# A change to a kernel

A Trainium2 kernel in raw Bass. Each change is traced through the code before it is run; then its result is given, and at the end why.

## The inputs

The reference program's inputs, by name, type and shape:

~~~text
x: float32 [16, 100, 128]
ctx_1024: float32 [16, 1444, 128]
mask_Bx1xSxS2_bf0: bool [16, 1, 100, 1444]
L0_xattn_wq_w: float32 [128, 128]
L0_xattn_wq_b: float32 [128]
L0_xattn_wk_w: float32 [128, 128]
L0_xattn_wk_b: float32 [128]
L0_xattn_wv_w: float32 [128, 128]
L0_xattn_wv_b: float32 [128]
L0_xattn_wo_w: float32 [128, 128]
L0_xattn_wo_b: float32 [128]
L0_xattn_ln_g: float32 [128]
L0_xattn_ln_b: float32 [128]
L0_ffn_router_w: float32 [128, 8]
L0_ffn_router_b: float32 [8]
L0_ffn_w1: float32 [8, 128, 1024]
L0_ffn_w2: float32 [8, 512, 128]
~~~

## The kernel

This version passes the check below. Parts that the changes do not touch are left out, as marked.

~~~python
from contextlib import ExitStack
import concourse.bass as bass
from concourse import mybir
ALU = mybir.AluOpType
ACT = mybir.ActivationFunctionType
AX = mybir.AxisListType.X
F32 = mybir.dt.float32
BF16 = mybir.dt.bfloat16
I32 = mybir.dt.int32
U8 = mybir.dt.uint8
P = 128
LN_EPS = 1e-5
# ... lines 13 to 19 stand in the diff
    def done(self, instruction):
        instruction.then_inc(self.semaphore, 1)
        self.count += 1
    def then(self, count=None):
        self.engine.wait_ge(self.semaphore, self.count if count is None else count)
def build(nc, x, params, ctx_rows, ctx_rest, mask, w1, w2, out):
    B, S, D = out.shape
    S2 = mask.shape[2]
    E, _, F2 = w1.shape
    FF = F2 // 2
    HD = D // HEADS
# ... lines 31 to 40 stand in the diff
    ZW = D + E
    TOKENS = B * S
    FC = FF // P
    MW = S2 // 4
    RING = 8
    RSTD, NMR, GATE, TOKEN = D, D + 1, D + 2, D + 3
# ... lines 47 to 63 stand in the diff
            return stack.enter_context(nc.sbuf_tensor(name, shape, dtype))
        def bank(name):
# ... lines 66 to 75 left out
        before, ones = sb("before", [S, S], BF16), sb("ones", [S, P], BF16)
# ... lines 77 to 97 left out
        masked, nan_or_0 = sb("masked", [S, B]), sb("nan_or_0", [S, B], I32)
# ... lines 99 to 105 left out
        rows = sb("rows", [S, B, ROW])
# ... lines 107 to 114 left out
        e_sum, e_inv = sb("e_sum", [S, GB]), sb("e_inv", [S, GB])
        rank = sb("rank", [S, GB, E])
# ... lines 117 to 123 stand in the diff
        tile_row_i, tile_row = sb("tile_row_i", [P, PT], I32), sb("tile_row", [P, PT])
        row_limit = sb("row_limit", [P, PT])
# ... lines 126 to 141 stand in the diff
        gate_s, actT = sb("gate_s", [P, 2, FF]), sb("actT", [P, 2, FF])
# ... lines 143 to 148 stand in the diff
        bank_x = bank("bank_x")
        w_at = GB * S
# ... lines 151 to 161 left out
        w1_in = [sem(f"w1_in{e}") for e in range(E)]
        w2_in = [sem(f"w2_in{e}") for e in range(E)]
        idle_set, half_set, pool_set = sem("idle_set"), sem("half_set"), sem("pool_set")
        ident_set = sem("ident_set")
        blank_set, blanked = sem("blank_set"), sem("blanked")
# ... lines 167 to 177 left out
        res_ready, o_kept, squared = sem("res_ready"), sem("o_kept"), sem("squared")
        r_rooted, h_counted, h_rooted = sem("r_rooted"), sem("h_counted"), sem("h_rooted")
        below_ready, th_ready, e1_ready = sem("below_ready"), sem("th_ready"), sem("e1_ready")
        mask_seen_all = sem("mask_seen_all")
        choice_ready, rank_done, place_ready = sem("choice_ready"), sem("rank_done"), sem("place_ready")
        early_placed, late_placed = sem("early_placed"), sem("late_placed")
        first_row_ready, table_ready = sem("first_row_ready"), sem("table_ready")
        slot_in = [sem(f"slot_in{n}") for n in range(SLOTS)]
        h2_ready, h2T_done = sem("h2_ready"), sem("h2T_done")
        h2T_kept = sem("h2T_kept")
        a_done, silu_done, g_done, act_ready = sem("a_done"), sem("silu_done"), sem("g_done"), sem("act_ready")
        y_done, out_ready = sem("y_done"), sem("out_ready")
# ... lines 190 to 196 stand in the diff
            return engine.If(all_done < 1)
        def own(h):
            return slice(FIRST[h], FIRST[h] + SIZES[h])
# ... lines 200 to 203 left out
        def pairs_to(h):
            return (FIRST[h] + SIZES[h]) // 2
        group_of = [h for h in range(len(SIZES)) for _ in pairs(h)]
        @block.sync
        def _(sp):
            def load_ctx(b):
                if b >= RING:
                    sp.wait_ge(gram_done, b - RING + 1)
                sp.dma_start(ctx_sb[:, b % RING, :], ctx_rows[b]).then_inc(ctx_in[b % RING], 16)
            def load_mask(g):
                for n in (2 * g, 2 * g + 1):
                    if n >= MASKS:
                        sp.wait_ge(mask_seen_all, 2 * (n - MASKS + 1))
                    sp.dma_start(mask_sb[:, n % MASKS, :],
                                 mask[:, 2 * n:2 * n + 2, :].rearrange("q b k -> q (b k)")).then_inc(mask_in[n % MASKS], 16)
            def load_x(g):
                sp.dma_start(x_sb[:, fours(g), :], x[g].rearrange("q (b d) -> q b d", d=D)).then_inc(x_in[g], 16)
            def load_rest(g):
                sp.wait_ge(rest_zeroed, g + 1)
                sp.dma_start(rest_sb[0:REST, g * GB * CW:(g + 1) * GB * CW], ctx_rest[g]).then_inc(rest_in[g], 16)
            def load_weights(e):
                sp.dma_start(w1_sb[:, e, :], w1[e]).then_inc(w1_in[e], 16)
                sp.dma_start(w2_sb[:, e, :], w2[e]).then_inc(w2_in[e], 16)
# ... lines 227 to 232 left out
            sp.dma_start(par[:, :], params[:, :]).then_inc(par_in, 16)
# ... lines 234 to 261 left out
            load_weights(6)
# ... lines 263 to 287 stand in the diff
            pool.memset(minus_half[:, :], -0.5).then_inc(half_set, 1)
            pool.memset(ident[:, :], 0.0).then_inc(pool_set, 1)
            pool.memset(head_mask[:, :], 1.0).then_inc(pool_set, 1)
            pool.wait_ge(pool_set, 2)
            pool.affine_select(out=ident[:, :], in_=ident[:, :], compare_op=ALU.not_equal, fill=1.0,
                               base=0, pattern=[[-1, P]], channel_multiplier=1).then_inc(ident_set, 1)
            heads = head_mask[:, :].rearrange("p (h d) -> p h d", d=HD)
            pool.affine_select(out=heads, in_=heads, compare_op=ALU.is_ge, fill=0.0, base=0,
                               pattern=[[-HD, HEADS], [0, HD]], channel_multiplier=1).then_inc(pool_set, 1)
            pool.memset(mean_of[:, :], 1.0 / P).then_inc(pool_set, 1)
            pool.wait_ge(pool_set, 4)
            pool.affine_select(out=heads, in_=heads, compare_op=ALU.is_ge, fill=0.0, base=HD - 1,
                               pattern=[[HD, HEADS], [0, HD]], channel_multiplier=-1).then_inc(pool_set, 1)
# ... lines 301 to 308 left out
            pool.memset(before[:, :], 1.0).then_inc(pool_set, 1)
            pool.memset(ones[:, :], 1.0).then_inc(pool_set, 1)
            pool.memset(upto[:, :, :], 1.0).then_inc(pool_set, 1)
            root_x(1)
            pool.wait_ge(pool_set, 8)
            pool.affine_select(out=before[:, :], in_=before[:, :], compare_op=ALU.is_gt, fill=0.0, base=0,
                               pattern=[[1, S]], channel_multiplier=-1).then_inc(pool_set, 1)
            pool.affine_select(out=upto[:, :, :], in_=upto[:, :, :], compare_op=ALU.is_ge, fill=0.0, base=0,
                               pattern=[[1, E], [-1, E]], channel_multiplier=0).then_inc(pool_set, 1)
            root_x(2)
            pool.iota(number_i[:, :], pattern=[[S, B]], base=0, channel_multiplier=1).then_inc(pool_set, 1)
            pool.iota(base_i[:, :], pattern=[[CAP, E]], base=0, channel_multiplier=0).then_inc(pool_set, 1)
# ... lines 321 to 327 stand in the diff
                n = SIZES[h]
                step.done(pool.tensor_scalar(r_var[:, :n], sq_sum[:, :n], 1.0 / D, LN_EPS, ALU.mult, ALU.add))
                step.then()
                pool.tensor_tensor(r_rstd[:, :n], r_var[:, :n], minus_half[:, :n], ALU.pow).then_inc(r_rooted, 1)
            def root_h(h):
# ... lines 333 to 336 left out
                pool.tensor_tensor(rows[:, own(h), RSTD], h_var[:, :n], minus_half[:, :n], ALU.pow).then_inc(h_rooted, 1)
            def place_rows(h, start=0, stop=None):
                pool.wait_ge(place_ready, h + 1)
                if h == 0:
                    pool.wait_ge(blanked, 16)
                for b in range(FIRST[h] + start, FIRST[h] + (SIZES[h] if stop is None else stop)):
                    pool.indirect_dma_start(out=token_rows[0:PLACES, :], in_=rows[:, b, :], in_offset=None,
                                            out_offset=bass.IndirectOffsetOnAxis(ap=place_i[:, b:b + 1], axis=0),
                                            bounds_check=last_place, oob_is_err=False,
# ... lines 346 to 352 stand in the diff
                for n in range(OUTS):
                    pool.wait_ge(out_written[n], 16 * ((tiles - n + OUTS - 1) // OUTS))
            root_r(0)
            root_h(0)
            place_rows(0, 0, 2)
# ... lines 358 to 374 stand in the diff
            all_written(TILES)
            with more_tiles(pool):
                for t in range(TILES, TILES_MAX):
                    scatter(t)
                all_written(TILES_MAX)
        @block.scalar
        def _(act_):
            act_.wait_ge(idle_set, 2)
            act_.activation(unused[:, :], idle[0:S, 0:1], ACT.Silu)
            def blank_tiles():
                act_.wait_ge(blank_set, 1)
                of = token_rows[0:PLACES].rearrange("(e c) n -> e c n", e=E)[:, 0:BLANK * P, :]
                act_.dma_start(of.rearrange("e (p k) n -> p e (k n)", p=P),
                               blank.unsqueeze(1).to_broadcast([P, E, BLANK * ROW])).then_inc(blanked, 16)
# ... lines 389 to 406 left out
            def widen():
                act_.wait_ge(par_in, 16)
                act_.activation(b_wide[:, :], b_col.to_broadcast([P, S]), ACT.Copy)
                act_.activation(bo_wide[:, :], bo_col.to_broadcast([P, S]), ACT.Copy).then_inc(wide_ready, 1)
            def keep_gram(pair):
                h = group_of[pair]
                act_.wait_ge(gram_done, 2 * pair + 2)
                if h > 0:
                    act_.wait_ge(u_done, h)
                    act_.wait_ge(w_done, h)
                j = 2 * pair - FIRST[h]
                act_.activation(gram[:, j:j + 2, :], bank_g[pair % 2][:, 0:2 * CW].rearrange("p (j d) -> p j d", j=2),
                                ACT.Copy).then_inc(gram_kept, 1)
# ... lines 420 to 430 left out
            def outer(h):
                n = SIZES[h]
                act_.wait_ge(w_done, h + 1)
                if h > 0:
                    act_.wait_ge(m_kept, h)
                act_.activation(w4[:, :n], bank_c[:, w_at:w_at + n], ACT.Identity, bias=bk_s2[:, 0:1]).then_inc(w4_ready, 1)
                act_.wait_ge(w4_ready, h + 1)
                for j in range(n):
                    last = act_.activation(w_bv[:, j, :], bv_mask[:, :], ACT.Identity, scale=w4[:, j:j + 1])
                last.then_inc(w_bv_ready, 1)
            def keep_c(h):
                n = SIZES[h]
                act_.wait_ge(c_done, h + 1)
                if h > 0:
                    act_.wait_ge(o_done, pairs_to(h - 1))
                act_.activation(ctxT[:, 0:n * S], bank_c[:, 0:n * S], ACT.Copy).then_inc(c_kept, 1)
            def squares(h):
                if h > 0:
                    act_.wait_ge(r_rooted, h)
                for j in range(SIZES[h]):
                    if j % 2 == 0:
                        act_.wait_ge(res_ready, (FIRST[h] + j) // 2 + 1)
                    last = act_.activation(square[:, j, :], res[:, j, :], ACT.Square, accum_out=sq_sum[:, j:j + 1])
                last.then_inc(squared, 1)
            def see_mask(g):
                if g > 0:
                    act_.wait_ge(mask_seen_all, GB * g)
                for b in range(g * GB, (g + 1) * GB):
                    n = b // 2
                    if b % 2 == 0:
                        act_.wait_ge(mask_in[n % MASKS], 16 * (n // MASKS + 1))
                    words = mask_sb[:, n % MASKS, (b % 2) * S2:(b % 2 + 1) * S2].bitcast(I32)
                    act_.activation(mask_seen[:, b % GB, :], words, ACT.Copy,
                                    accum_out=masked[:, b:b + 1]).then_inc(mask_seen_all, 1)
            def exponents(h):
                act_.wait_ge(below_ready, h + 1)
                n = SIZES[h]
                act_.activation(th[:, :n, :], below[:, :n, :], ACT.Tanh, scale=0.5).then_inc(th_ready, 1)
                act_.wait_ge(th_ready, h + 1)
                act_.activation(e1[:, :n, :], th[:, :n, :], ACT.Identity, bias=1.0, scale=-1.0).then_inc(e1_ready, 1)
            def normalise(t):
                act_.wait_ge(slot_in[t % SLOTS], 16 * (t // SLOTS + 1))
                if t >= 2:
                    act_.wait_ge(h2T_done, t - 1)
                s = t % SLOTS
                act_.activation(h2[:, t % 2, :], slots[:, s, 0:D], ACT.Identity, bias=slots[:, s, NMR:NMR + 1],
                                scale=slots[:, s, RSTD:RSTD + 1]).then_inc(h2_ready, 1)
            def keep_h2T(t):
                act_.wait_ge(h2T_done, t + 1)
                if t >= 2:
                    act_.wait_ge(g_done, t - 1)
                act_.activation(h2T[:, t % 2, :], ps_h2T, ACT.Copy).then_inc(h2T_kept, 1)
            def silu(t):
                act_.wait_ge(a_done, t + 1)
                if t >= 2:
                    act_.wait_ge(act_ready, t - 1)
                act_.activation(gate_s[:, t % 2, :], bank_g[0][:, :], ACT.Silu).then_inc(silu_done, 1)
# ... lines 488 to 513 left out
            outer(1)
            exponents(0)
            see_mask(1)
            keep_c(1)
# ... lines 518 to 542 stand in the diff
            normalise(2)
            silu(1)
# ... lines 545 to 552 stand in the diff
                    keep_h2T(t + 1)
                if t + 2 < E:
# ... lines 555 to 572 stand in the diff
                for t in range(start, stop):
                    silu(t)
# ... lines 575 to 586 stand in the diff
            v.memset(idle[:, 0:256], 0.0).then_inc(idle_set, 1)
# ... lines 588 to 594 stand in the diff
                step.done(v.memset(digit[:, :, n, :], float(8 ** n)))
            def over(a):
                return a.unsqueeze(2).to_broadcast([S, a.shape[1], E])
            def for_all(a, n):
                return a.unsqueeze(1).to_broadcast([a.shape[0], n, a.shape[1]])
# ... lines 600 to 607 left out
            def shift_x(g):
                v.wait_ge(x_rooted, g + 1)
                v.wait_ge(x_counted, g + 1)
                v.scalar_tensor_tensor(out=x_nb[:, fours(g)], in0=x_mv[:, fours(g), 0], scalar=-1.0, in1=x_rstd[:, fours(g)],
                                       op0=ALU.mult, op1=ALU.mult).then_inc(x_nb_ready, 1)
# ... lines 613 to 619 left out
            v.tensor_scalar(bq_dk[:, :], bq_col, 1.0 / DK, None, ALU.mult).then_inc(consts_ready, 1)
# ... lines 621 to 625 left out
            v.tensor_scalar(rg[:, :], rwC[:, :], g_col, None, ALU.mult).then_inc(rg_ready, 1)
# ... lines 627 to 632 left out
            v.tensor_tensor(rr[:, E:2 * E], rg[:, :], ps_mean_g, ALU.subtract).then_inc(rr_ready, 1)
            v.wait_ge(pool_set, 5)
            v.tensor_tensor(bv_mask[:, :], bv_rows, head_mask[:, :], ALU.mult).then_inc(consts_ready, 1)
# ... lines 636 to 645 left out
            def take_parts(g):
# ... lines 647 to 649 left out
                v.tensor_tensor(part_b[:, fours(g), :], parts[:, :, E:2 * E], for_all(row_consts[:, E:2 * E], GB),
                                ALU.add).then_inc(part_kept, 1)
# ... lines 652 to 657 left out
            def take_u(h):
                n = SIZES[h]
                v.wait_ge(u_done, h + 1)
                v.wait_ge(s_bk_ready, pairs_to(h))
                if h > 0:
                    v.wait_ge(m_done, h)
                v.tensor_tensor(u_sb[:, :n, :], bank_u[:, 0:n * D].rearrange("p (j d) -> p j d", j=n), s_bk[:, :n, :],
                                ALU.add).then_inc(u_kept, 1)
            def take_m(h):
                n = SIZES[h]
                v.wait_ge(m_done, h + 1)
                if h > 0:
                    v.wait_ge(c_done, h)
                step.done(v.tensor_tensor(m_sb[:, :n, :], bank_m[:, 0:n * D].rearrange("p (j d) -> p j d", j=n),
                                          for_all(head_mask[:, :], n), ALU.mult))
                v.wait_ge(w_bv_ready, h + 1)
                step.then()
                v.tensor_tensor(m_sb[:, :n, :], m_sb[:, :n, :], w_bv[:, :n, :], ALU.add).then_inc(m_kept, 1)
            def take_o(h):
# ... lines 677 to 679 left out
                for pair in pairs(h):
                    v.wait_ge(o_done, pair + 1)
                    batches = slice(2 * pair, 2 * pair + 2)
                    of = slice(2 * pair - FIRST[h], 2 * pair - FIRST[h] + 2)
                    bank_ = last_o if h == LAST else bank_o[pair - FIRST[h] // 2]
                    rows_of = bank_[0:S, 0:2 * ZW].rearrange("q (j n) -> q j n", j=2)
                    v.tensor_tensor(res[:, of, :], rows_of[:, :, 0:D], xln[:, batches, :], ALU.add).then_inc(res_ready, 1)
                    v.tensor_tensor(z1[:, of, :], rows_of[:, :, D:ZW], part_b[:, batches, :], ALU.add).then_inc(o_kept, 1)
                v.wait_ge(res_ready, pairs_to(h))
                step.done(v.tensor_tensor(res_g[:, :n, :], res[:, :n, :], for_all(g_rows[0:S], n), ALU.mult))
            def take_x1(h):
# ... lines 691 to 693 left out
                v.wait_ge(o_kept, pairs_to(h))
# ... lines 695 to 711 left out
            def choose(h):
# ... lines 713 to 726 left out
                v.tensor_tensor(below[:, :n, :], logit[:, :n, :], over(best[:, :n]), ALU.subtract).then_inc(below_ready, 1)
                v.wait_ge(below_ready, h + 1)
                step.done(v.scalar_tensor_tensor(out=score[:, :n, :], in0=below[:, :n, :], scalar=0.0, in1=first_w[:, :n, :],
                                                 op0=ALU.is_ge, op1=ALU.mult))
                step.then()
# ... lines 732 to 738 stand in the diff
                step.done(v.tensor_tensor(rank[:, :n, :], ps_rank[:, 0:n * E].rearrange("p (j e) -> p j e", j=n),
# ... lines 740 to 747 stand in the diff
                                                 op0=ALU.add, op1=ALU.mult))
                step.done(v.tensor_tensor(next_free[:, :], next_free[:, :], ps_count, ALU.add))
                step.then()
                step.done(v.tensor_reduce(e_sum[:, :n], e3[:, :n, :], AX, ALU.add))
                step.then()
                step.done(v.reciprocal(e_inv[:, :n], e_sum[:, :n]))
                step.then()
                step.done(v.tensor_tensor(rows[:, own(h), GATE], e_inv[:, :n], nan_or_0[:, own(h)].bitcast(F32), ALU.add))
                step.then()
# ... lines 757 to 769 stand in the diff
                step.done(v.tensor_scalar(late_i[:, :], late_rows[:, :], float(P - 1), None, ALU.add))
# ... lines 771 to 787 stand in the diff
                                              jumps[:, n, 0:E - 1].unsqueeze(1).to_broadcast([P, PT, E - 1]), ALU.mult))
                step.then()
                step.done(v.tensor_reduce(moved[:, :, :], jumped[:, :, :, :], AX, ALU.add))
# ... lines 791 to 812 stand in the diff
                if t >= 2:
                    v.wait_ge(y_done, t - 1)
                v.tensor_tensor(actT[:, t % 2, :], gate_s[:, t % 2, :], bank_g[1][:, :], ALU.mult).then_inc(act_ready, 1)
            def finish(t):
                v.wait_ge(y_done, t + 1)
# ... lines 818 to 823 stand in the diff
            take_parts(1)
            take_u(0)
            prepare(0)
            take_m(0)
            take_parts(2)
            prepare(1)
            take_parts(3)
# ... lines 831 to 895 stand in the diff
            with more_tiles(v):
                for t in range(TILES, TILES_MAX):
                    name_rows(t)
                    product(t)
# ... lines 900 to 903 left out
        def _(pe):
# ... lines 905 to 907 left out
            def gram_of(b, start=0, stop=FULL + 1):
# ... lines 909 to 947 left out
            def router_mean():
                pe.wait_ge(par_in, 16)
                pe.wait_ge(pool_set, 5)
# ... lines 951 to 960 left out
            def u_of(h):
                n = SIZES[h]
                pe.wait_ge(gram_kept, pairs_to(h))
# ... lines 964 to 980 left out
            def c_of(h):
                pe.wait_ge(m_kept, h + 1)
                pe.wait_ge(q_kept, (FIRST[h] + SIZES[h] + GB - 1) // GB)
# ... lines 984 to 990 left out
            def o_of(h):
# ... lines 992 to 996 left out
                else:
                    pe.wait_ge(o_kept, pairs_to(h - 1))
# ... lines 999 to 1005 left out
            def ranks_of(h):
                size = SIZES[h]
                pe.wait_ge(choice_ready, h + 1)
                if h == 0:
                    pe.wait_ge(pool_set, 10)
# ... lines 1011 to 1014 left out
                for j in range(size - 1):
                    n = size - 1 - j
                    pe.matmul(ps_rank[:, (j + 1) * E:size * E].rearrange("q (n e) -> q n e", n=n), ones[:, 0:S],
                              choice[:, j:j + 1, :].to_broadcast([S, n, E]), start=False, stop=(n == 1))
                for j in range(size):
                    last = pe.matmul(ps_count, ones[:, :], choice[:, j, :], start=(j == 0), stop=(j == size - 1))
                last.then_inc(rank_done, 1)
# ... lines 1022 to 1028 stand in the diff
            def up(t, part):
                if t >= 1:
                    pe.wait_ge(*((silu_done, t) if part == 0 else (act_ready, t)))
# ... lines 1032 to 1038 stand in the diff
                    last = pe.matmul(bank_g[part][:, c * P:(c + 1) * P], w1_sb[:, t % E, at:at + P], h2T[:, t % 2, :],
                                     start=True, stop=True)
                last.then_inc((a_done, g_done)[part], 1)
            def down(t, expert):
# ... lines 1043 to 1048 stand in the diff
                for c in range(FC):
                    last = pe.matmul(ps_y[t % 2], actT[:, t % 2, c * P:(c + 1) * P], w2_of[:, c * D:(c + 1) * D],
                                     start=(c == 0), stop=(c == FC - 1))
                last.then_inc(y_done, 1)
# ... lines 1053 to 1086 left out
            gram_of(6)
            gram_of(7)
            gram_of(8, 0, 4)
            u_of(1)
# ... lines 1091 to 1129 stand in the diff
            m_of(4)
            up(1, 0)
            h2T_of(2)
            up(1, 1)
# ... lines 1134 to 1136 left out
            def tile(t, stop, expert_of):
                up(t, 0)
                if t + 1 < stop:
# ... lines 1140 to 1166 stand in the diff
                h2T_of(TILES)
                for t in range(TILES, TILES_MAX):
                    up(t, 0)
                    if t + 1 < TILES_MAX:
# ... lines 1171 to 1175 left out
def kernel(**inputs):
# ... lines 1177 to 1183 left out
    B, S2, D = ctx.shape
    E, FF, _ = w2.shape
    full = S2 // P
    rows = np.ones((B, P, full, D + 1), np.float32)
# ... lines 1188 to 1204 left out
        args.append(nc.dram_tensor(name, a.shape, mybir.dt.from_np(a.dtype), kind="ExternalInput").ap())
# ... lines 1206 to 1208 left out
~~~

## The check

Each version is built for the chip and then run in the instruction-level simulator with its race detector on. The run must end, and the outputs must be finite and agree with the reference within bounds. A version can fail by a data race, a semaphore race, a deadlock, NaN or inf, wrong values, a read of memory that it has not written, or a refusal by the build. The simulator fills memory that was never written with NaN and refuses most reads of bytes that still belong to an earlier tile.

## Change 1, to the kernel above

~~~diff
--- before.py
+++ after.py
@@ -13,7 +13,7 @@
 HEADS = 16
 DK = 2.828125
 NAN_BITS = 2143289344.0
-SKIP = 1000000.0
+SKIP = 1000000
 class Steps:
     def __init__(self, engine, semaphore):
         self.engine, self.semaphore, self.count = engine, semaphore, 0
@@ -31,10 +31,10 @@
     assert D == P and HD == 8 and FF % P == 0 and S2 % 4 == 0
     GB = 4
     NG = B // GB
-    SIZES = (4, 4, 2, 4, 2)
+    SIZES = (4, 4, 4, 2, 2)
     FIRST = tuple(sum(SIZES[:h]) for h in range(len(SIZES)))
     LAST = len(SIZES) - 1
-    EARLY = 3
+    EARLY = 2
     FULL = S2 // P
     REST = S2 - FULL * P
     CW = D + 1
@@ -47,17 +47,18 @@
     ROW = D + 4
     CAP = P + (TOKENS + P - 1) // P * P
     PLACES = E * CAP
-    LATE_MAX = (TOKENS - P + E * (P - 1)) // P
-    LATE = E + 2
+    FIXED = 2 * E
+    EXTRA_MAX = (TOKENS - P - 1) // P
+    EXTRA = 2
     PACK = 8
-    WORDS = (LATE_MAX + PACK - 1) // PACK
+    WORDS = (EXTRA_MAX + PACK - 1) // PACK
     PT = WORDS * PACK
-    SLOTS, OUTS = 8, 8
+    SLOTS, OUTS = FIXED, 8
     AHEAD = 2
     BLANK = 3
     MASKS = 4
-    assert E <= 8 and LATE < LATE_MAX and sum(SIZES) == B and max(SIZES) == GB
-    token_rows = nc.dram_tensor("token_rows", (PLACES + LATE_MAX * P, ROW), F32, kind="Internal").ap()
+    assert E <= 8 and EXTRA < EXTRA_MAX and sum(SIZES) == B and max(SIZES) == GB
+    token_rows = nc.dram_tensor("token_rows", (PLACES, ROW), F32, kind="Internal").ap()
     out_rows = out.rearrange("b s d -> (b s) d")
     with ExitStack() as stack:
         def sb(name, shape, dtype=F32):
@@ -117,7 +118,6 @@
         place_i = sb("place_i", [S, B], I32)
         base_i, base = sb("base_i", [P, E], I32), sb("base", [P, E])
         next_free, closed = sb("next_free", [P, E]), sb("closed", [P, E])
-        filled = sb("filled", [P, E])
         number_i = sb("number_i", [S, B], I32)
         lane_i, lane = sb("lane_i", [P, 1], I32), sb("lane", [P, 1])
         tile_no_i, tile_no = sb("tile_no_i", [P, PT], I32), sb("tile_no", [P, PT])
@@ -126,16 +126,16 @@
         upto = sb("upto", [P, E, E])
         digit = sb("digit", [P, WORDS, PACK, E - 1])
         late_i, late_tiles_i = sb("late_i", [P, E], I32), sb("late_tiles_i", [P, E], I32)
-        late_fe, late_upto = sb("late_fe", [P, E, E]), sb("late_upto", [P, E])
+        extras, late_fe, late_upto = sb("extras", [P, E]), sb("late_fe", [P, E, E]), sb("late_upto", [P, E])
         jumps = sb("jumps", [P, 2, E])
         late_rows = sb("late_rows", [P, E])
         past = sb("past", [P, PT, E - 1])
         packed = sb("packed", [P, PT, E - 1])
         jumped, moved = sb("jumped", [P, PT, 2, E - 1]), sb("moved", [P, PT, 2])
         experts_f, experts_i = sb("experts_f", [P, WORDS]), sb("experts_i", [P, WORDS + 1], I32)
-        first_row_i = sb("first_row_i", [P, PT], I32)
-        unfilled = sb("unfilled", [P, E + PT])
-        token = sb("token", [P, E + PT], I32)
+        first_row, first_row_i, last_row = sb("first_row", [P, PT]), sb("first_row_i", [P, PT], I32), sb("last_row", [P, 1])
+        unfilled = sb("unfilled", [P, PT])
+        token = sb("token", [P, PT], I32)
         slots = sb("slots", [P, SLOTS, ROW])
         h2 = sb("h2", [P, 2, D])
         h2T = sb("h2T", [P, 2, P])
@@ -143,6 +143,7 @@
         out_sb = sb("out_sb", [P, OUTS, D])
         unused = sb("unused", [S, 1])
         blank = slots[:, 0:BLANK, :].rearrange("p k n -> p (k n)")
+        row_token, slot_words = rows[:, :, TOKEN].bitcast(I32), slots[:, :, :].bitcast(I32)
         bank_g = [bank("bank_g0"), bank("bank_g1")]
         bank_u, bank_m, bank_c = bank("bank_u"), bank("bank_m"), bank("bank_c")
         bank_o = [bank("bank_o0"), bank("bank_o1")]
@@ -190,7 +191,7 @@
         out_written = [sem(f"out_written{n}") for n in range(OUTS)]
         dve, pool_step = sem("dve_step"), sem("pool_step")
         block = stack.enter_context(nc.Block())
-        TILES, TILES_MAX = E + LATE, E + LATE_MAX
+        TILES, TILES_MAX = FIXED + EXTRA, FIXED + EXTRA_MAX
         def more_tiles(engine):
             engine.wait_ge(table_ready, 1)
             all_done = engine.value_load(experts_i[0:1, WORDS:WORDS + 1], min_val=0, max_val=1)
@@ -263,25 +264,24 @@
             load_weights(7)
             def load_tile(t, first):
                 if t >= SLOTS:
-                    sp.wait_ge(out_ready, t - SLOTS + 1)
+                    before_it = t - SLOTS
+                    sp.wait_ge(out_written[before_it % OUTS], 16 * (before_it // OUTS + 1))
                 sp.dma_start(slots[:, t % SLOTS, :], first).then_inc(slot_in[t % SLOTS], 16)
             sp.wait_ge(early_placed, 16 * FIRST[EARLY])
             for e in range(E):
                 load_tile(e, token_rows[e * CAP:e * CAP + P, :])
-            def first_row(n):
-                return sp.value_load(first_row_i[0:1, n:n + 1], min_val=0, max_val=PLACES + LATE_MAX * P - P)
-            def load_late_rows(n, first):
-                load_tile(E + n, token_rows[bass.ds(first, P), :])
+            sp.wait_ge(late_placed, 16 * (B - FIRST[EARLY]))
+            for e in range(E):
+                load_tile(E + e, token_rows[e * CAP + P:e * CAP + 2 * P, :])
+            def load_extra(n):
+                first = sp.value_load(first_row_i[0:1, n:n + 1], min_val=0, max_val=PLACES - P)
+                load_tile(FIXED + n, token_rows[bass.ds(first, P), :])
             sp.wait_ge(first_row_ready, 1)
-            firsts = [first_row(n) for n in range(2)]
-            sp.wait_ge(late_placed, 16 * (B - FIRST[EARLY]))
-            for n in range(2):
-                load_late_rows(n, firsts[n])
-            for n in range(2, LATE):
-                load_late_rows(n, first_row(n))
+            for n in range(EXTRA):
+                load_extra(n)
             with more_tiles(sp):
-                for n in range(LATE, LATE_MAX):
-                    load_late_rows(n, first_row(n))
+                for n in range(EXTRA, EXTRA_MAX):
+                    load_extra(n)
         @block.gpsimd
         def _(pool):
             step = Steps(pool, pool_step)
@@ -321,7 +321,7 @@
             root_x(3)
             pool.iota(lane_i[:, :], pattern=[[0, 1]], base=0, channel_multiplier=1).then_inc(pool_set, 1)
             pool.iota(tile_no_i[:, :], pattern=[[1, PT]], base=0, channel_multiplier=0).then_inc(pool_set, 1)
-            pool.iota(tile_row_i[:, :], pattern=[[P, PT]], base=P, channel_multiplier=0).then_inc(pool_set, 1)
+            pool.iota(tile_row_i[:, :], pattern=[[P, PT]], base=2 * P, channel_multiplier=0).then_inc(pool_set, 1)
             last_place, last_token = pool.to_reg(PLACES - 1), pool.to_reg(TOKENS - 1)
             def root_r(h):
                 pool.wait_ge(squared, h + 1)
@@ -346,7 +346,8 @@
                                             ).then_inc(early_placed if h < EARLY else late_placed, 16)
             def scatter(t):
                 pool.wait_ge(out_ready, t + 1)
-                pool.indirect_dma_start(out=out_rows[:, :], out_offset=bass.IndirectOffsetOnAxis(ap=token[:, t:t + 1], axis=0),
+                of = slot_words[:, t, TOKEN:TOKEN + 1] if t < FIXED else token[:, t - FIXED:t - FIXED + 1]
+                pool.indirect_dma_start(out=out_rows[:, :], out_offset=bass.IndirectOffsetOnAxis(ap=of, axis=0),
                                         in_=out_sb[:, t % OUTS, :], in_offset=None, bounds_check=last_token,
                                         oob_is_err=False).then_inc(out_written[t % OUTS], 16)
             def all_written(tiles):
@@ -358,17 +359,16 @@
             root_r(1)
             place_rows(0, 2)
             root_h(1)
+            place_rows(1)
             root_r(2)
-            place_rows(1, 0, 1)
             root_h(2)
-            place_rows(1, 1)
-            place_rows(2)
             root_r(3)
+            place_rows(2, 0, 2)
             root_h(3)
+            place_rows(2, 2)
             root_r(4)
-            place_rows(3, 0, 2)
             root_h(4)
-            place_rows(3, 2)
+            place_rows(3)
             place_rows(4)
             for t in range(TILES):
                 scatter(t)
@@ -518,25 +518,25 @@
             squares(1)
             keep_gram(4)
             column_sums(4)
-            outer(2)
             see_mask(2)
-            keep_c(2)
-            exponents(1)
-            squares(2)
             keep_gram(5)
             column_sums(5)
-            exponents(2)
+            exponents(1)
+            outer(2)
+            see_mask(3)
+            keep_c(2)
             keep_gram(6)
             column_sums(6)
+            squares(2)
             outer(3)
-            see_mask(3)
             keep_c(3)
             normalise(0)
+            exponents(2)
+            keep_gram(7)
             keep_h2T(0)
-            squares(3)
-            keep_gram(7)
             column_sums(7)
             normalise(1)
+            squares(3)
             silu(0)
             outer(4)
             keep_h2T(1)
@@ -545,8 +545,8 @@
             keep_h2T(2)
             normalise(3)
             keep_c(4)
+            squares(4)
             exponents(3)
-            squares(4)
             for t in range(2, E):
                 silu(t)
                 if t + 1 < E:
@@ -555,18 +555,27 @@
                     normalise(t + 2)
                 if t == 4:
                     exponents(4)
+            normalise(E)
+            keep_h2T(E)
+            normalise(E + 1)
+            for t in range(E, FIXED):
+                silu(t)
+                if t + 1 < FIXED:
+                    keep_h2T(t + 1)
+                if t + 2 < FIXED:
+                    normalise(t + 2)
             act_.wait_ge(table_ready, 1)
             def word(w):
                 return act_.value_load(experts_i[0:1, w:w + 1], min_val=0, max_val=8 ** PACK - 1)
-            words = [word(w) for w in range((LATE + PACK - 1) // PACK)]
-            def load_late_weights(n):
-                t = E + n
+            words = [word(w) for w in range((EXTRA + PACK - 1) // PACK)]
+            def load_extra_weights(n):
+                t = FIXED + n
                 expert = (words[n // PACK] >> (3 * (n % PACK))) & 7
                 act_.wait_ge(g_done, t - E + 1)
                 act_.dma_start(w1_sb[:, t % E, :], w1[bass.ds(expert, 1)].rearrange("o p n -> p (o n)")).then_inc(w1_in[t % E], 16)
-            def late_tiles(start, stop):
+            def extra_tiles(start, stop):
                 for n in range(AHEAD):
-                    load_late_weights(start - E + n)
+                    load_extra_weights(start - FIXED + n)
                 normalise(start)
                 keep_h2T(start)
                 normalise(start + 1)
@@ -575,12 +584,12 @@
                     if t + 1 < stop:
                         keep_h2T(t + 1)
                     if t + 2 < stop:
-                        load_late_weights(t + 2 - E)
+                        load_extra_weights(t + 2 - FIXED)
                         normalise(t + 2)
-            late_tiles(E, TILES)
+            extra_tiles(FIXED, TILES)
             with more_tiles(act_):
                 words += [word(w) for w in range(len(words), WORDS)]
-                late_tiles(TILES, TILES_MAX)
+                extra_tiles(TILES, TILES_MAX)
         @block.vector
         def _(v):
             step = Steps(v, dve)
@@ -588,7 +597,9 @@
             v.memset(idle[:, 256:512], 0.0).then_inc(idle_set, 1)
             for g in range(NG):
                 v.memset(rest_sb[:, g * GB * CW:(g + 1) * GB * CW], 0.0).then_inc(rest_zeroed, 1)
-            v.memset(blank, 0.0).then_inc(blank_set, 1)
+            step.done(v.memset(blank, 0.0))
+            step.then()
+            v.memset(slot_words[:, 0:BLANK, TOKEN], SKIP).then_inc(blank_set, 1)
             for e in range(E):
                 step.done(v.memset(first_w[:, :, e], float(E - e)))
             for n in range(PACK):
@@ -732,7 +743,9 @@
                 step.done(v.tensor_reduce(best[:, :n], score[:, :n, :], AX, ALU.max))
                 step.then()
                 v.tensor_tensor(choice[:, :n, :], score[:, :n, :], over(best[:, :n]), ALU.is_equal).then_inc(choice_ready, 1)
-                step.done(v.tensor_copy(rows[:, own(h), TOKEN], number_i[:, own(h)]))
+            def note_masks(start, stop):
+                v.wait_ge(mask_seen_all, stop)
+                step.done(v.tensor_scalar(nan_or_0[:, start:stop], masked[:, start:stop], 0.0, NAN_BITS, ALU.is_gt, ALU.mult))
             def place(h):
                 n = SIZES[h]
                 v.wait_ge(rank_done, h + 1)
@@ -740,8 +753,6 @@
                                           for_all(next_free[0:S, :], n), ALU.add))
                 v.wait_ge(e1_ready, h + 1)
                 step.done(v.reciprocal(e2[:, :n, :], e1[:, :n, :]))
-                v.wait_ge(mask_seen_all, FIRST[h] + n)
-                step.done(v.tensor_scalar(nan_or_0[:, own(h)], masked[:, own(h)], 0.0, NAN_BITS, ALU.is_gt, ALU.mult))
                 step.then()
                 step.done(v.tensor_tensor(rank[:, :n, :], rank[:, :n, :], choice[:, :n, :], ALU.mult))
                 step.done(v.scalar_tensor_tensor(out=e3[:, :n, :], in0=th[:, :n, :], scalar=1.0, in1=e2[:, :n, :],
@@ -757,13 +768,9 @@
                 with nc.allow_low_precision(reason="the sum is a whole number below 2 to the 24"):
                     v.tensor_reduce(place_i[:, own(h)], rank[:, :n, :], AX, ALU.add).then_inc(place_ready, 1)
             def close_first_tiles():
-                step.done(v.tensor_tensor(filled[:, :], next_free[:, :], base[:, :], ALU.subtract))
-                step.done(v.tensor_scalar(closed[:, :], base[:, :], float(P), None, ALU.add))
-                step.then()
-                step.done(v.tensor_scalar(unfilled[:, 0:E], filled[:, :], lane[:, 0:1], None, ALU.is_le))
                 step.done(v.tensor_tensor(next_free[:, :], next_free[:, :], closed[:, :], ALU.max))
                 step.then()
-            def count_late_tiles():
+            def count_extra_tiles():
                 step.then()
                 step.done(v.tensor_tensor(late_rows[:, :], next_free[:, :], closed[:, :], ALU.subtract))
                 step.then()
@@ -771,17 +778,21 @@
                 step.then()
                 step.done(v.tensor_single_scalar(late_tiles_i[:, :], late_i[:, :], P.bit_length() - 1, ALU.logical_shift_right))
                 step.then()
-                step.done(v.tensor_tensor(late_fe[:, :, :], late_tiles_i[:, :].unsqueeze(1).to_broadcast([P, E, E]), upto[:, :, :],
+                step.done(v.tensor_scalar(extras[:, :], late_tiles_i[:, :], -1.0, 0.0, ALU.add, ALU.max))
+                step.then()
+                step.done(v.tensor_tensor(late_fe[:, :, :], extras[:, :].unsqueeze(1).to_broadcast([P, E, E]), upto[:, :, :],
                                           ALU.mult))
-                step.done(v.tensor_scalar(jumps[:, 0, :], late_tiles_i[:, :], float(-P), float(CAP), ALU.mult, ALU.add))
+                step.done(v.tensor_scalar(jumps[:, 0, :], extras[:, :], float(-P), float(CAP), ALU.mult, ALU.add))
+                step.done(v.tensor_scalar(last_row[:, :], extras[:, E - 1:E], float(P), float((E - 1) * CAP + P), ALU.mult, ALU.add))
                 step.then()
                 step.done(v.tensor_reduce(late_upto[:, :], late_fe[:, :, :], AX, ALU.add))
+                step.done(v.tensor_scalar(last_row[:, :], last_row[:, :], float((E - 1) * CAP + 2 * P), None, ALU.max))
                 step.done(v.tensor_tensor(jumps[:, 1, 0:E - 1], next_free[:, 1:E], next_free[:, 0:E - 1], ALU.subtract))
                 step.then()
                 step.done(v.tensor_tensor(past[:, :, :], tile_no[:, :].unsqueeze(2).to_broadcast([P, PT, E - 1]),
                                           late_upto[:, 0:E - 1].unsqueeze(1).to_broadcast([P, PT, E - 1]), ALU.is_ge))
                 step.done(v.tensor_tensor(jumps[:, 1, 0:E - 1], jumps[:, 1, 0:E - 1], jumps[:, 0, 0:E - 1], ALU.subtract))
-            def find_late_rows():
+            def find_extra_rows():
                 step.then()
                 for n in range(2):
                     step.done(v.tensor_tensor(jumped[:, :, n, :], past[:, :, :],
@@ -791,22 +802,24 @@
                 step.done(v.tensor_tensor(packed[:, :, :], past[:, :, :], digit[:, :, :, :].rearrange("p w n e -> p (w n) e"),
                                           ALU.mult))
                 step.then()
-                v.tensor_tensor(first_row_i[:, :], moved[:, :, 0], tile_row[:, :], ALU.add).then_inc(first_row_ready, 1)
+                step.done(v.tensor_tensor(first_row[:, :], moved[:, :, 0], tile_row[:, :], ALU.add))
                 step.done(v.tensor_reduce(experts_f[:, :], packed[:, :, :].rearrange("p (w n) e -> p w (n e)", w=WORDS), AX,
                                           ALU.add))
-                step.done(v.tensor_scalar(experts_i[:, WORDS:WORDS + 1], late_upto[:, E - 1:E], LATE + 0.5, None, ALU.is_le))
-                step.then()
+                step.done(v.tensor_scalar(experts_i[:, WORDS:WORDS + 1], late_upto[:, E - 1:E], EXTRA + 0.5, None, ALU.is_le))
+                step.then()
+                v.tensor_scalar(first_row_i[:, :], first_row[:, :], last_row[:, 0:1], None, ALU.min).then_inc(first_row_ready, 1)
                 v.tensor_copy(experts_i[:, 0:WORDS], experts_f[:, :]).then_inc(table_ready, 1)
-            def limit_late_rows():
+            def limit_extra_rows():
                 step.done(v.tensor_scalar(row_limit[:, :], tile_row[:, :], next_free[:, 0:1], None, ALU.subtract))
                 step.then()
-                step.done(v.scalar_tensor_tensor(out=unfilled[:, E:E + PT], in0=moved[:, :, 1], scalar=lane[:, 0:1],
+                step.done(v.scalar_tensor_tensor(out=unfilled[:, :], in0=moved[:, :, 1], scalar=lane[:, 0:1],
                                                  in1=row_limit[:, :], op0=ALU.subtract, op1=ALU.is_le))
                 step.then()
             def name_rows(t):
                 v.wait_ge(slot_in[t % SLOTS], 16 * (t // SLOTS + 1))
-                step.done(v.scalar_tensor_tensor(out=token[:, t:t + 1], in0=unfilled[:, t:t + 1], scalar=SKIP,
-                                                 in1=slots[:, t % SLOTS, TOKEN:TOKEN + 1], op0=ALU.mult, op1=ALU.max))
+                n = t - FIXED
+                step.done(v.scalar_tensor_tensor(out=token[:, n:n + 1], in0=unfilled[:, n:n + 1], scalar=float(SKIP),
+                                                 in1=slot_words[:, t % SLOTS, TOKEN:TOKEN + 1], op0=ALU.mult, op1=ALU.max))
             def product(t):
                 v.wait_ge(silu_done, t + 1)
                 v.wait_ge(g_done, t + 1)
@@ -818,6 +831,8 @@
                 if t >= OUTS:
                     v.wait_ge(out_written[t % OUTS], 16 * (t // OUTS))
                 s = t % SLOTS
+                if t >= FIXED:
+                    step.then()
                 v.scalar_tensor_tensor(out=out_sb[:, t % OUTS, :], in0=ps_y[t % 2], scalar=slots[:, s, GATE:GATE + 1],
                                        in1=slots[:, s, 0:D], op0=ALU.mult, op1=ALU.add).then_inc(out_ready, 1)
             take_parts(0)
@@ -831,65 +846,71 @@
             prepare(2)
             take_o(0)
             v.wait_ge(pool_set, 15)
+            step.done(v.tensor_copy(row_token[:, :], number_i[:, :]))
             step.done(v.tensor_copy(base[:, :], base_i[:, :]))
             step.done(v.tensor_copy(next_free[:, :], base_i[:, :]))
             step.done(v.tensor_copy(lane[:, :], lane_i[:, :]))
             step.done(v.tensor_copy(tile_no[:, :], tile_no_i[:, :]))
             step.done(v.tensor_copy(tile_row[:, :], tile_row_i[:, :]))
+            step.then()
+            step.done(v.tensor_scalar(closed[:, :], base[:, :], float(P), None, ALU.add))
             take_x1(0)
             prepare(3)
+            note_masks(0, FIRST[1])
             take_u(1)
             choose(0)
             take_m(1)
             place(0)
             take_o(1)
+            note_masks(FIRST[1], FIRST[2])
+            take_x1(1)
+            choose(1)
             take_u(2)
-            take_x1(1)
+            place(1)
             take_m(2)
-            choose(1)
+            close_first_tiles()
             take_o(2)
-            place(1)
+            note_masks(FIRST[2], B)
+            take_u(3)
             take_x1(2)
+            take_m(3)
             choose(2)
+            take_o(3)
             place(2)
-            take_u(3)
-            take_m(3)
-            close_first_tiles()
-            take_o(3)
             take_u(4)
-            name_rows(0)
-            take_x1(3)
             product(0)
             take_m(4)
-            choose(3)
-            name_rows(1)
+            take_x1(3)
             product(1)
             take_o(4)
+            choose(3)
             finish(0)
-            place(3)
-            name_rows(2)
             product(2)
             take_x1(4)
+            place(3)
+            product(3)
             finish(1)
-            name_rows(3)
-            product(3)
             choose(4)
+            place(4)
             finish(2)
-            name_rows(4)
             product(4)
-            place(4)
-            count_late_tiles()
             finish(3)
-            name_rows(5)
             product(5)
-            find_late_rows()
             finish(4)
-            name_rows(6)
             product(6)
-            limit_late_rows()
             finish(5)
-            for t in range(7, TILES):
-                name_rows(t)
+            product(7)
+            count_extra_tiles()
+            finish(6)
+            product(8)
+            find_extra_rows()
+            finish(7)
+            product(9)
+            limit_extra_rows()
+            finish(8)
+            for t in range(10, TILES):
+                if t >= FIXED:
+                    name_rows(t)
                 product(t)
                 finish(t - 1)
             finish(TILES - 1)
@@ -1022,7 +1043,7 @@
             def h2T_of(t):
                 pe.wait_ge(h2_ready, t + 1)
                 if t == 0:
-                    pe.wait_ge(o_kept, pairs_to(LAST - 1))
+                    pe.wait_ge(o_kept, pairs_to(LAST - 2))
                 else:
                     pe.wait_ge(h2T_kept, t)
                 pe.transpose(ps_h2T, h2[:, t % 2, :], ident[:, :]).then_inc(h2T_done, 1)
@@ -1032,7 +1053,7 @@
                 else:
                     pe.wait_ge(gram_kept, B // 2 - 1 + part)
                 if part == 0:
-                    pe.wait_ge(w1_in[t % E], 16 * (t // E + 1))
+                    pe.wait_ge(w1_in[t % E], 16 * max(1, t // E))
                     pe.wait_ge(h2T_kept, t + 1)
                 for c in range(FC):
                     at = part * FF + c * P
@@ -1043,6 +1064,8 @@
                 pe.wait_ge(act_ready, t + 1)
                 if t >= 2:
                     pe.wait_ge(out_ready, t - 1)
+                elif t == 0:
+                    pe.wait_ge(o_kept, pairs_to(LAST - 1))
                 if t < E:
                     pe.wait_ge(w2_in[t], 16)
                 w2_of = w2_sb[:, bass.ds(expert, 1), :].rearrange("p o n -> p (o n)")
@@ -1091,39 +1114,40 @@
             gram_of(8, 4, 9)
             m_of(1)
             gram_of(8, 9)
+            ranks_of(0)
             gram_of(9, 0, 5)
             c_of(1)
-            ranks_of(0)
             gram_of(9, 5, 8)
             o_of(1)
             gram_of(9, 8)
-            gram_of(10, 0, 4)
+            gram_of(10)
+            gram_of(11)
+            gram_of(12, 0, 4)
             u_of(2)
-            gram_of(10, 4, 8)
+            gram_of(12, 4, 7)
+            ranks_of(1)
+            gram_of(12, 7, 9)
             m_of(2)
-            gram_of(10, 8)
-            gram_of(11, 0, 7)
+            gram_of(12, 9)
+            gram_of(13, 0, 5)
             c_of(2)
-            gram_of(11, 7, 10)
+            gram_of(13, 5, 8)
             o_of(2)
-            gram_of(11, 10)
-            ranks_of(1)
-            gram_of(12)
-            gram_of(13)
-            ranks_of(2)
+            gram_of(13, 8)
             gram_of(14, 0, 4)
             u_of(3)
-            gram_of(14, 4, 9)
+            gram_of(14, 4, 10)
             m_of(3)
-            gram_of(14, 9)
-            gram_of(15, 0, 5)
+            gram_of(14, 10)
+            gram_of(15, 0, 7)
             c_of(3)
-            gram_of(15, 5, 8)
+            gram_of(15, 7, 10)
             o_of(3)
-            gram_of(15, 8, 9)
+            gram_of(15, 10, 11)
             h2T_of(0)
-            gram_of(15, 9)
+            gram_of(15, 11)
             up(0, 0)
+            ranks_of(2)
             u_of(4)
             h2T_of(1)
             up(0, 1)
@@ -1140,27 +1164,32 @@
                     h2T_of(t + 1)
                 up(t, 1)
                 down(t - 1, expert_of(t - 1))
-            def early(t):
-                return t
+            def fixed(t):
+                return t % E
             up(2, 0)
             h2T_of(3)
+            up(2, 1)
             ranks_of(3)
-            up(2, 1)
             down(1, 1)
-            tile(3, E, early)
-            tile(4, E, early)
+            tile(3, E, fixed)
+            tile(4, E, fixed)
             ranks_of(4)
             for t in range(5, E):
-                tile(t, E, early)
+                tile(t, E, fixed)
+            h2T_of(E)
+            down(E - 1, E - 1)
+            up(E, 0)
+            h2T_of(E + 1)
+            up(E, 1)
+            for t in range(E + 1, FIXED):
+                tile(t, FIXED, fixed)
             pe.wait_ge(table_ready, 1)
             words = [pe.value_load(experts_i[0:1, w:w + 1], min_val=0, max_val=8 ** PACK - 1) for w in range(WORDS)]
-            def late(t):
-                return t if t < E else (words[(t - E) // PACK] >> (3 * ((t - E) % PACK))) & 7
-            experts = [late(t) for t in range(TILES_MAX)]
             def expert_of(t):
-                return experts[t]
-            h2T_of(E)
-            for t in range(E, TILES):
+                n = t - FIXED
+                return fixed(t) if n < 0 else (words[n // PACK] >> (3 * (n % PACK))) & 7
+            h2T_of(FIXED)
+            for t in range(FIXED, TILES):
                 tile(t, TILES, expert_of)
             down(TILES - 1, expert_of(TILES - 1))
             with more_tiles(pe):
~~~

### Trace

1. The diff, in order.
- SKIP becomes an integer. SIZES becomes (4,4,4,2,2), so FIRST=(0,4,8,12,14); EARLY=2.
- LATE gives way to FIXED=16 tiles plus EXTRA=2. SLOTS=16. token_rows shrinks to PLACES rows.
- `filled` goes. `extras`, `first_row`, `last_row`, `row_token` and `slot_words` arrive.
- SP: slot reuse waits on out_written; second tiles are loaded after late_placed, then the extras.
- Pool: tile_row base 2P, token source of `scatter`, place_rows order.
- ACT: order, tiles 8..15, weights for extras only.
- DVE: integer SKIP in the blank, `note_masks`, table arithmetic, `step.then()` in `finish`, order.
- PE: h2T_of(0) waits LAST-2, down(0) waits o_kept, w1_in count, order.

2. New names. `slot_words` is written by `v.memset(slot_words[:, 0:BLANK, TOKEN], SKIP)` after `step.then()` over the blank memset, and only the second memset increments blank_set. The blanking DMA therefore sees both. 1000000 exceeds TOKENS-1, so blank rows are out of bounds and skipped. `row_token` is copied from number_i after pool_set 15. Counting the increments gives 15 at the tile_row iota, so number_i (11th) is complete. The values are below 2^24, so the copy is exact. `place(0)` passes `step.then()` before place_ready, so Pool reads finished tokens.

3. Does any reader of a fixed tile lack the slot_in wait that went with name_rows? DVE `finish(t)` reads GATE after `y_done >= t+1`. That came from down(t), from act_ready, from h2T, from `normalise(t)`, which waits slot_in at the full 16. `scatter(t)` waits out_ready t+1 on the same chain. All 16 increments stand for landed data, as the Trainium skill's DMA page says.

4. Slot reuse. Tile 16 uses slot 0; SP waits out_written[0] >= 16. Could tile 8's scatter help meet that while tile 0's is in flight? `finish(8)` waits out_written[0] >= 16 before out_ready 9, and scatter(8) waits for that, so the two never overlap. Tile 24: before_it=8, wait 32. name_rows(16) waits slot_in[0] >= 32, correct for a second load. out_sb for t=16 waits 32, tiles 0 and 8.

5. Token of extras: name_rows(16), product(16), finish(15), name_rows(17), product(17), finish(16). finish(16) does `step.then()` before out_ready 17, so scatter(16) reads a complete column. Columns n=0..EXTRA_MAX-1 fit PT.

6. Table arithmetic. extras=max(late_tiles-1,0). For expert e the row is e*CAP - P*sum(extras before e) + 2P + nP; its first extra tile gives e*CAP+2P, right after the fixed two. Padding tiles are clamped to last_row = max(7CAP+P+P*extras7, 7CAP+2P). If extras7 is 0 this is the third tile, inside BLANK=3. Would a clamped repeat write twice? `unfilled` uses the unclamped `moved[:, :, 1]` and tile_row: a padding tile starts at or beyond 7CAP+2P+P*extras7 >= next_free[7], so every lane is skipped. The load also stays within PLACES-P: with all tokens at expert 7 the last tile begins at least one tile below the end of its CAP. `last_row` is rewritten only after `step.then()` and read after another.

7. EXTRA_MAX. An expert with more than 128 early rows can hold at most TOKENS-P rows past its first tile, hence (TOKENS-P-1)//P extras. With fewer early rows only the late half counts. The bound holds.

8. Closing. close_first_tiles follows place(1), matching EARLY=2; `closed` was computed after the base copy and many `then`s earlier. Late rows start at e*CAP+128 or above, outside the first-tile loads. Second tiles wait late_placed 16*8=128, eight placements in groups 2..4. place_rows(2,0,2) and (2,2) cover 8,9 and 10,11.

9. note_masks(8,16) comes after take_o(2) and waits mask_seen_all 16. see_mask(3) precedes keep_c(2) on ACT, and c must be kept before o_of(2). Its mask loads wait at most 8, met by see_mask(1).

10. Deadlock, first trips. PE ranks_of(0) needs choose(0), which comes before take_m(1); ACT exponents(0) precedes keep_c(1). Middle: exponents(1) needs choose(1), after take_o(1) and squares(1), both earlier; ranks_of(1) precedes m_of(2), and place(1) precedes take_m(2). Group 2: up(0,0) needs keep_h2T(0), behind exponents(2) and keep_gram(7). choose(2) precedes place(2) on DVE, and gram_of(15,11) precedes up(0,0). No cycle.

11. Later: DVE issues product(3) before finish(1). product(3) needs y_done 2 and g_done 4. down(1) waits no out_ready, and up(3,1) needs act_ready 3. down(2) needs only out_ready 1. Then place(4) needs ranks_of(4), after down(3), which waits act_ready 4 and out_ready 2; both are earlier on DVE. exponents(4) waits choose(4), already issued. It closes.

12. Fixed second round: h2T_of(8) waits h2_ready 9, from normalise(8) after silu(7). down(7) waits out_ready 6, finish(5), earlier than product(8). up(8,0) waits w1_in[0] >= 16; t=16 gives 32, t=24 gives 48. The reload of w1 slot 0 waits g_done 9, after up(8).

13. PSUM. h2T_of(0) now needs only o_kept 6, while group 3 has the single pair 6 in bank_o[0]. If ps_h2T lies in bank_o[1], that bank's last use was pair 5, which is kept. down(0) adds o_kept 7, which protects bank_o[0] if ps_y[0] lies there. The lines that place ps_h2T, ps_y, last_o and ps_rank are left out; the two changed waits fit such a layout, and nothing printed contradicts it. up(0,0) waits gram_kept 7 and up(0,1) waits 8, freeing bank_g.

14. gram buffer: keep_gram(7) is group 4, j=0, waits u_done 4 and w_done 4, so PE's reads of group 3 are over. keep_gram(5) is group 2, j=2. c_of(3) wants q_kept (14+3)//4=4, met by keep_q(3).

15. Space: 8 more slots add 8*132*4=4224 bytes per partition, less the smaller PT tables. The total cannot be formed.

16. Weighing. No fault was reached in the printed code. The riskiest new access is h2T_of(0) after `o_kept` 6; it is closed by group 3's single pair using `bank_o[0]` together with down(0)'s wait for 7, subject to the unseen bank layout. Next is the scatter's direct read of slot tokens, closed by SP's wait on out_written. The forecast is a pass.

Verdict before the run: it passes the check (chance of passing: 77 in 100).

### Result

The version passed the check.

## Why change 1 passed

A near version produced NaN or inf:

~~~text
NonfiniteError: token_rows has 16896 nan elements, 100%
~~~

From that version to this one:

~~~diff
--- before.py
+++ after.py
@@ -134,5 +134,5 @@
         jumped, moved = sb("jumped", [P, PT, 2, E - 1]), sb("moved", [P, PT, 2])
         experts_f, experts_i = sb("experts_f", [P, WORDS]), sb("experts_i", [P, WORDS + 1], I32)
-        first_row_i = sb("first_row_i", [P, PT], I32)
+        first_row, first_row_i, last_row = sb("first_row", [P, PT]), sb("first_row_i", [P, PT], I32), sb("last_row", [P, 1])
         unfilled = sb("unfilled", [P, PT])
         token = sb("token", [P, PT], I32)
@@ -784,6 +784,8 @@
                                           ALU.mult))
                 step.done(v.tensor_scalar(jumps[:, 0, :], extras[:, :], float(-P), float(CAP), ALU.mult, ALU.add))
+                step.done(v.tensor_scalar(last_row[:, :], extras[:, E - 1:E], float(P), float((E - 1) * CAP + P), ALU.mult, ALU.add))
                 step.then()
                 step.done(v.tensor_reduce(late_upto[:, :], late_fe[:, :, :], AX, ALU.add))
+                step.done(v.tensor_scalar(last_row[:, :], last_row[:, :], float((E - 1) * CAP + 2 * P), None, ALU.max))
                 step.done(v.tensor_tensor(jumps[:, 1, 0:E - 1], next_free[:, 1:E], next_free[:, 0:E - 1], ALU.subtract))
                 step.then()
@@ -801,9 +803,10 @@
                                           ALU.mult))
                 step.then()
-                v.tensor_tensor(first_row_i[:, :], moved[:, :, 0], tile_row[:, :], ALU.add).then_inc(first_row_ready, 1)
+                step.done(v.tensor_tensor(first_row[:, :], moved[:, :, 0], tile_row[:, :], ALU.add))
                 step.done(v.tensor_reduce(experts_f[:, :], packed[:, :, :].rearrange("p (w n) e -> p w (n e)", w=WORDS), AX,
                                           ALU.add))
                 step.done(v.tensor_scalar(experts_i[:, WORDS:WORDS + 1], late_upto[:, E - 1:E], EXTRA + 0.5, None, ALU.is_le))
                 step.then()
+                v.tensor_scalar(first_row_i[:, :], first_row[:, :], last_row[:, 0:1], None, ALU.min).then_inc(first_row_ready, 1)
                 v.tensor_copy(experts_i[:, 0:WORDS], experts_f[:, :]).then_inc(table_ready, 1)
             def limit_extra_rows():
~~~

The easiest break is the padding extras. `for n in range(EXTRA)` always loads two extra tiles, even when the experts need fewer. Past the last real extra, the unclamped `moved[:, :, 0]` plus `tile_row` keeps stepping by P through expert E-1's region. Only `0:BLANK * P`, three tiles per expert, is blanked. With no extras at all, n=0 starts at (E-1)*CAP+2P, which is blanked. n=1 starts at (E-1)*CAP+3P, which nothing has written.

The near version stored that unclamped sum as `first_row_i`. Its message reports 16896 NaN elements, 100%. That is 128 rows of 132 words, exactly one whole tile of `token_rows`. Which n was read is not printed.

This version takes `ALU.min` with `last_row`, the larger of (E-1)*CAP+P+P*extras and (E-1)*CAP+2P. Padding therefore rereads either the blanked third tile or expert E-1's last real extra tile. The rereads write nothing: `unfilled` uses the unclamped `moved[:, :, 1]` and `tile_row`, so every lane of a padding tile gets SKIP and the scatter's bounds check drops it.

`step.then()` orders `first_row` and `last_row` before the min, and `first_row_ready` is now raised by the min itself. The rule against unwritten memory comes from the check, and the message shows it. No chip run is shown.

The trace in hindsight. Step 6 decided it: it found the clamp, the blanked third tile and the skipped lanes, though step 16 ranked `h2T_of(0)` as riskier.

Step 11 is false in "down(2) needs only out_ready 1": `down` also waits for act_ready 3 and w2_in[2] at 16. Its conclusion stands, because product(2) is issued before product(3).

Step 13 guessed where `ps_h2T` and `ps_y` lie, and step 14 used the left-out body of `keep_q`. The pass settles, for the simulator, the bank layout doubt and the absence of a deadlock in steps 10 to 12; that the version was built settles the space doubt of step 15. Cases such as all tokens at expert 7 are not shown to have been run.

To carry over. When a fixed number of tiles is loaded from computed row offsets, run the padding tiles by hand and check that each whole tile lies in rows that were written or blanked, and that a clamped reread writes nothing.
